# Two-layer attention and mixture-of-experts network over four batches

A Trainium2 kernel in Tile, and a series of changes to it. Each change is traced through the code, then its result is given.

The network runs `l0_xattn`, `l0_attn`, `l0_ffn`, `l1_xattn` and `l1_self` in turn on 1024 tokens of width 256 that stay in SBUF. In `l1_self` a loop over `i` handles one attention unit per step: TensorE forms scores into `sc` banks and, two units ahead, the scores for the maxima into `mx` banks, ScalarE takes the exponential, VectorE reduces, and `weigh` accumulates the output. The projections, normalisations, feed-forward layers and experts of each batch are generators (`before_first`, `after_first`, `after_second`) that `between` and `through` advance piece by piece between the attention steps. An estimated clock `now` and a lag per piece decide which generator may go next. Tile supplies the semaphores and the slots, and `manual_schedule()` surrounds the code that fixes the order of the interleaved work.

## The inputs

The reference program's inputs, by name, type and shape:

~~~text
x: float32 [4, 256, 256]
ctx_1024: float32 [4, 4096, 256]
mask_BxS2_bk0: bool [4, 4096]
L0_xattn_Wq_w: float32 [1024, 256]
L0_xattn_Wq_b: float32 [1024]
L0_xattn_out_w: float32 [256, 1024]
L0_xattn_out_b: float32 [256]
L0_attn_pos: float32 [511, 1, 256]
L0_attn_in_proj_weight: float32 [768, 256]
L0_attn_in_proj_bias: float32 [768]
L0_attn_pos_proj_weight: float32 [256, 256]
L0_attn_pos_proj_bias: float32 [256]
L0_attn_out_proj_weight: float32 [256, 256]
L0_attn_out_proj_bias: float32 [256]
L0_attn_r_w_bias: float32 [16, 16]
L0_attn_r_r_bias: float32 [16, 16]
L0_ffn_g_shared: float32 [256]
L0_ffn_W1_s: float32 [2, 256, 1024]
L0_ffn_b1_s: float32 [2, 1024]
L0_ffn_W2_s: float32 [2, 1024, 256]
L0_ffn_b2_s: float32 [2, 256]
L0_ffn_g_routed: float32 [256]
L0_ffn_W1_r: float32 [8, 256, 1024]
L0_ffn_b1_r: float32 [8, 1024]
L0_ffn_W2_r: float32 [8, 1024, 256]
L0_ffn_b2_r: float32 [8, 256]
L0_ffn_centroids: float32 [256, 8]
L1_xattn_Wq: float32 [256, 256]
L1_xattn_bq: float32 [256]
L1_xattn_Wkv: float32 [256, 512]
L1_xattn_bkv: float32 [512]
L1_xattn_Wo: float32 [256, 256]
L1_xattn_bo: float32 [256]
L1_attn_Wq: float32 [256, 256]
L1_attn_bq: float32 [256]
L1_attn_Wk: float32 [256, 256]
L1_attn_bk: float32 [256]
L1_attn_Wv: float32 [256, 256]
L1_attn_bv: float32 [256]
L1_attn_Wo: float32 [256, 256]
L1_attn_bo: float32 [256]
L1_attn_W1: float32 [256, 1024]
L1_attn_b1: float32 [1024]
L1_attn_W2: float32 [1024, 256]
L1_attn_b2: float32 [256]
L1_attn_g1: float32 [256]
L1_attn_beta1: float32 [256]
L1_attn_g2: float32 [256]
L1_attn_beta2: float32 [256]
L1_ffn_Wq: float32 [256, 256]
L1_ffn_bq: float32 [256]
L1_ffn_Wk: float32 [256, 256]
L1_ffn_bk: float32 [256]
L1_ffn_Wv: float32 [256, 256]
L1_ffn_bv: float32 [256]
L1_ffn_Wo: float32 [256, 256]
L1_ffn_bo: float32 [256]
L1_ffn_g1: float32 [256]
L1_ffn_be1: float32 [256]
L1_ffn_g2: float32 [256]
L1_ffn_be2: float32 [256]
L1_ffn_Wg: float32 [256, 8]
L1_ffn_bg: float32 [8]
L1_ffn_We: float32 [8, 256, 256]
L1_ffn_bexp: float32 [8, 256]
~~~

## The kernel

This version passes the check below. Parts that the changes do not touch are left out, as marked.

~~~python
from contextlib import ExitStack
import numpy as np
import concourse.bacc as bacc
import concourse.bass as bass
import concourse.tile as tile
from concourse import mybir
from concourse.bass_utils import run_bass_kernel_spmd
from concourse.masks import make_identity
F32 = mybir.dt.float32
U8 = mybir.dt.uint8
I32 = mybir.dt.int32
AF = mybir.ActivationFunctionType
ALU = mybir.AluOpType
AX = mybir.AxisListType
P = 128
B = 4
S = 256
NT = B * S
TT = NT // P
D = 256
DC = D // P
NK = 4096
H = 16
HD = D // H
G = 4
SLAB = 512
NS = NK // SLAB
KC = NK // P
FF = 1024
FC = FF // P
NE = 8
SLOT_TILES = (2 * NT + NE * (P - 1)) // P
EPS = 1e-5
EPS_RMS = float(np.finfo(np.float32).eps)
MASKED = -1e30
UNITS = 4
UNIT_MASK = (HD, 0)
UNIT_MAX = (HD + 1, 1)
VW = HD + 1
VC = 4
COLS = [
# ... lines 42 to 47 left out
ROWS = [
    ("x0_ob", D), ("a0_ob", D), ("x1_ob", D), ("a1_ob", D), ("a1_b2", D), ("f1_ob", D), ("f1_bg", NE),
]
CONSTS = [("pick", 4), ("heads", 8), ("before", NE * NE), ("below", P), ("bounds", NE), ("tiles", SLOT_TILES)]
def _at(table):
    out, n = {}, 0
    for name, width in table:
        out[name] = slice(n, n + width)
        n += width
    return out, n
COL_AT, N_COLS = _at(COLS)
ROW_AT, N_ROWS = _at(ROWS)
CONST_AT, N_CONSTS = _at(CONSTS)
class Net:
    def __init__(self, ctx, tc, a, out):
        self.tc, self.nc, self.a, self.out = tc, tc.nc, a, out
        nc = tc.nc
        pool = lambda name, bufs, **kw: ctx.enter_context(tc.tile_pool(name=name, bufs=bufs, **kw))
# ... lines 66 to 71 left out
        self.ident = self.const.tile([P, P], F32, name="ident")
        make_identity(nc, self.ident)
        self.cols = self.const.tile([P, N_COLS], F32, name="cols")
        self.consts = self.const.tile([P, N_CONSTS], F32, name="consts")
        nc.sync.dma_start(self.cols, a["cols"])
        nc.sync.dma_start(self.consts, a["consts"])
        self.ones = self.const.tile([1, P], F32, name="ones")
        nc.vector.memset(self.ones, 1.0)
        self.all_ones = self.const.tile([P, P], F32, name="all_ones")
        nc.vector.memset(self.all_ones, 1.0)
    def block(self, ctx, name, sc=(2, 2), mm=3):
        psum = bass.MemoryType.PSUM
        new = lambda n, bufs, **kw: ctx.enter_context(
            self.tc.tile_pool(name=f"{name}_{n}", bufs=bufs, reuse_waits="tile", **kw)
        )
        self.ps_sc = new("ps_sc", sc[0], space=psum)
        self.sc_banks = sc[1]
        self.ps_mm = new("ps_mm", mm, space=psum)
        self.ps_o = new("ps_o", 1, space=psum)
        self.act = new("sb", 1)
        return self.act
    def col(self, name, i=0):
        at = COL_AT[name].start + i
        return self.cols[:, at : at + 1]
    def row(self, name):
        at = ROW_AT[name]
        n = at.stop - at.start
        return self.load(self.act, name, [1, n], self.a["rows"][:, at])
    def konst(self, name):
        return self.consts[:, CONST_AT[name]]
    def name(self, what):
        self.n += 1
        return f"{what}_{self.n}"
    def mm_tile(self, what="mm"):
        return self.ps_mm.tile([P, 512], F32, tag="mm", name=self.name(what))
    def sc_tile(self, what="sc"):
        return self.ps_sc.tile([P, self.sc_banks, 512], F32, tag="sc", name=self.name(what))
    def load(self, pool, name, shape, src, tag=None, bufs=None):
        t = pool.tile(shape, F32, tag=tag or name, name=self.name(name), bufs=bufs)
        self.nc.sync.dma_start(t, src)
        return t
    def load_w(self, pool, name, tag=None, bufs=None):
        src = self.a[name]
        k, n = src.shape
        return self.load(pool, name, [P, k // P, n], src.rearrange("(k p) n -> p k n", p=P), tag, bufs)
    def evacuate(self, dst, src, bias=None):
        self.turn ^= 1
        if self.turn:
# ... lines 120 to 125 left out
        else:
            self.nc.scalar.activation(dst, src, AF.Identity, bias=bias)
    def contract(self, out, pairs, bias=None):
        nc = self.nc
        if bias is not None:
            pairs = [*pairs, (self.ones[:, : out.shape[0]], bias)]
        for i, (w, m) in enumerate(pairs):
            nc.tensor.matmul(out, w, m, start=i == 0, stop=i == len(pairs) - 1)
    def rsqrt_parts(self, v, eps):
        nc = self.nc
        shape = [P, v.shape[1]]
        new = lambda i, dtype=F32: self.small.tile(shape, dtype, tag=f"rs{i}", name=self.name(f"rs{i}"), bufs=3)
        ve, guess, t, r = new(0), new(1, I32), new(2), new(3)
        nc.vector.tensor_scalar(ve, v, eps, None, ALU.add)
        nc.vector.tensor_scalar(guess, ve.bitcast(I32), -0.5, float(0x5F3759DF), ALU.mult, ALU.add)
        nc.vector.tensor_scalar(ve, ve, -0.5, None, ALU.mult)
        last = guess.bitcast(F32)
        for i in range(3):
            nc.vector.tensor_mul(t, last, last)
            nc.vector.tensor_mul(t, t, ve)
            nc.vector.scalar_tensor_tensor(r, t, 1.5, last, op0=ALU.add, op1=ALU.mult)
            last = r
            if i == 0:
                yield
        yield r
    def rsqrt(self, v, eps):
        *_, r = self.rsqrt_parts(v, eps)
        return r
    def twice_normed(self, x, z, zn):
        nc = self.nc
        small = lambda what, shape: self.small.tile(shape, F32, tag=what, name=self.name(what))
# ... lines 157 to 178 left out
    def normed(self, x, out, tiles=range(TT)):
        nc = self.nc
        n = len(tiles)
        stats = self.small.tile([P, n, 6], F32, tag="bn", name=self.name("bn"))
        mv = self.small.tile([P, n, 2], F32, tag="mv", name=self.name("mv"))
        for k, i in enumerate(tiles):
            nc.vector.bn_stats(stats[:, k, :], x[:, i, :])
            nc.vector.bn_aggr(mv[:, k, :], stats[:, k, :])
        rstd = self.rsqrt(mv[:, :, 1], EPS)
        for k, i in enumerate(tiles):
            nc.vector.tensor_scalar(
                out[:, i, :], x[:, i, :], mv[:, k, 0:1], rstd[:, k : k + 1], ALU.subtract, ALU.mult
            )
        return out
    def tokens(self, what, pool=None, bufs=None):
        return (pool or self.act).tile([P, TT, D], F32, tag=what, name=self.name(what), bufs=bufs)
    def transposed(self, src, what, scale=None, shift=None, pool=None):
        nc = self.nc
        out = (pool or self.act).tile([P, DC, NT], F32, tag=what, name=self.name(what))
# ... lines 198 to 212 left out
    def top2(self, score, logit, pool=None):
# ... lines 214 to 217 left out
        more, same = (pool.tile(shape, F32, tag=f"top{i}", name=self.name(f"top{i}")) for i in range(2))
# ... lines 219 to 224 left out
        step = pool.tile([P, n, NE * NE], F32, tag="top2", name=self.name("top2"))
# ... lines 226 to 228 left out
        rank = pool.tile([P, n, NE], F32, tag="rank", name=self.name("rank"))
        nc.vector.tensor_reduce(rank, step.rearrange("p t (e j) -> p t e j", j=NE), AX.X, ALU.add)
        nc.vector.tensor_scalar(rank, rank, 2.0, None, ALU.is_lt)
        return rank
    def halves(self, dsts, ps, bias, m, scalar_only=False):
        nc = self.nc
        for half, dst in enumerate(dsts):
            b, own = self.col(bias, 2 * m + half), self.col("half", half)
            if half and not scalar_only:
                nc.vector.tensor_scalar(dst, ps, own, b, ALU.mult, ALU.add)
            else:
                nc.scalar.activation(dst, ps, AF.Identity, bias=b, scale=own)
    def output_row(self, w, value_bias, bias):
        ps = self.mm_tile("ob")
        pairs = [(self.col(value_bias, u), w[:, u, :]) for u in range(UNITS)]
# ... lines 244 to 247 left out
    def negated_maxima(self, pool):
        out = []
        for half in range(2):
            out.append(pool.tile([P, S // P, P], F32, tag=f"negm{half}", name=self.name("negm")))
            self.nc.gpsimd.memset(out[half], 0.0)
        return out
    def turned(self, ps, src):
        for t in range(S // P):
            self.nc.tensor.transpose(ps[:, t * P : (t + 1) * P], src[:, t, :], self.ident)
        return ps[:, :S]
    def sums(self, pool, acc, o):
# ... lines 259 to 264 left out
        rec = pool.tile([P, S // P, 4], F32, tag="rec", name=self.name("rec"), bufs=2)
        nc.vector.reciprocal(rec, ps.rearrange("p (t j) -> p t j", j=4))
        wide = pool.tile([P, S // P, P], F32, tag="wide", name=self.name("wide"), bufs=2)
# ... lines 268 to 270 left out
        return wide
    def project_out(self, ctx, w, row, i, into, first=0):
        ps = self.mm_tile("po")
        self.contract(ps[:, :D], [(ctx[:, u, i * P : (i + 1) * P], w[:, u, :]) for u in range(UNITS)], row)
        into(first + i, ps[:, :D])
    def l0_xattn(self, x):
        nc, a = self.nc, self.a
        with ExitStack() as ctx:
# ... lines 279 to 282 left out
            qT = pool.tile([P, 8, NT], F32, name="x0_qT")
# ... lines 284 to 293 left out
            for b in range(B):
                prod = self.sc_tile("gram")
                for n in range(4):
                    t = pool.tile([P, 8, D + 1], F32, tag="ctx", name=self.name("ctx"), bufs=3)
# ... lines 298 to 310 left out
                gram = pool.tile([P, DC, D + 1], F32, tag="gram", name=self.name("gram"), bufs=2)
                nc.vector.tensor_copy(gram, prod[:, :, : D + 1])
                gw = pool.tile([P, DC, 1024], F32, tag="gw", name=self.name("gw"), bufs=2)
# ... lines 314 to 319 left out
                sums = pool.tile([1, 2, 1024], F32, tag="sums", name=self.name("sums"), bufs=2)
# ... lines 321 to 328 left out
                kv = pool.tile([P, 8, P], F32, tag="kv", name=self.name("kv"), bufs=2)
# ... lines 330 to 342 left out
                for i in range(2 * b, 2 * b + 2):
# ... lines 344 to 351 left out
                    e = pool.tile([P, 2, 512], F32, tag="e", name=self.name("e"), bufs=2)
                    eh = e.rearrange(heads, d=64)
                    mx = self.small.tile([P, H], F32, tag="x0m", name=self.name("x0m"))
# ... lines 355 to 357 left out
                    sm = self.small.tile([P, H], F32, tag="x0s", name=self.name("x0s"))
# ... lines 359 to 361 left out
                    eT = pool.tile([P, 8, P], F32, tag="eT", name=self.name("eT"), bufs=2)
# ... lines 363 to 371 left out
    def l0_attn(self, x):
        nc, a = self.nc, self.a
        with ExitStack() as ctx:
# ... lines 375 to 379 left out
            bias = pool.tile([P, 4 * D], F32, name="a0_bias")
            nc.sync.dma_start(bias, a["a0_bias"].partition_broadcast(P))
            nc.vector.tensor_add(bias[:, :D], bias[:, :D], bias[:, 3 * D :])
            qrb = pool.tile([P, DC], F32, name="a0_qrb")
            nc.vector.tensor_add(qrb, self.cols[:, COL_AT["a0_qb"]], self.cols[:, COL_AT["a0_rr"]])
            NR = 2 * B - 1
            enc = pool.tile([P, DC, 8, NR], F32, name="a0_enc")
            pT = pool.tile([P, DC, NR], F32, name="a0_posT")
# ... lines 388 to 399 left out
            qrT = pool.tile([P, DC, NT], F32, name="a0_qrT")
# ... lines 401 to 406 left out
            qkv = pool.tile([P, TT, 3 * D], F32, name="a0_qkv")
            bd = pool.tile([P, TT, DC, 8 * NR], F32, name="a0_bd")
# ... lines 409 to 426 left out
            for half in range(2):
                own = qkv.rearrange("p (t f) n -> p t f n", f=2)[:, :, half, :]
                sc = pool.tile([P, B, H, B], F32, tag="sc0", name=self.name("sc0"), bufs=2)
                for t in range(B):
                    prod = pool.tile([P, B, D], F32, tag="prod", name=self.name("prod"), bufs=2)
# ... lines 432 to 440 left out
                m = self.small.tile([P, B * H], F32, tag="m0", name=self.name("m0"))
# ... lines 442 to 447 left out
                for t in range(B):
                    prod = pool.tile([P, B, D], F32, tag="prod", name=self.name("prod"), bufs=2)
# ... lines 450 to 466 left out
    def place(self, pool, kept, chosen, gates):
# ... lines 468 to 470 left out
        def new(shape, dtype=F32, into=pool):
            n[0] += 1
            return into.tile(shape, dtype, name=self.name(f"place{n[0]}"))
# ... lines 474 to 527 left out
        part = pool.tile(each, F32, tag="h", name=self.name("part"), bufs=2)
# ... lines 529 to 535 left out
    def l0_ffn(self, x):
        nc, a = self.nc, self.a
        with ExitStack() as ctx:
# ... lines 539 to 543 left out
            zero = pool.tile([P, D], F32, name="f0_zero")
# ... lines 545 to 548 left out
            gates = pool.tile([P, TT, NE + 2], F32, name="f0_gates")
            nc.gpsimd.memset(gates, 1.0)
            chosen = pool.tile([P, TT, NE], F32, name="f0_chosen")
            u = self.normed(x, self.tokens("xn"))
            w1_all, w2_all = (pool.tile([P, NE, DC * FF], F32, name=f"f0_w{n}_all") for n in (1, 2))
            with self.tc.tile_pool(name="f0_shared", bufs=1, reuse_waits="tile") as first:
                weights = {}
                def shared_weights(e):
                    weights[e] = (
                        self.load(first, "w1", [P, DC, FF], a["f0_W1_s"][e].rearrange("(k p) n -> p k n", p=P)),
                        self.load(first, "w2", [P, FC, D], a["f0_W2_s"][e].rearrange("(k p) n -> p k n", p=P)),
                    )
                shared_weights(0)
                uT = self.transposed(u, "xT", pool=first)
                score = first.tile([P, TT, NE], F32, name="f0_score")
# ... lines 564 to 568 left out
                logit = first.tile([P, TT, NE], F32, name="f0_logit")
# ... lines 570 to 574 left out
                total = self.small.tile([P, TT], F32, tag="total", name=self.name("total"))
# ... lines 576 to 579 left out
                ms = self.small.tile([P, TT], F32, tag="ms", name=self.name("ms"))
                for i in range(TT):
                    sq = first.tile([P, D], F32, tag="sq", name=self.name("sq"), bufs=2)
# ... lines 583 to 597 left out
                for i in range(TT):
                    ps = self.mm_tile("gT")
                    nc.tensor.transpose(ps[: NE + 2, :P], gates[:, i, :], self.ident)
                    gT = self.small.tile([NE + 2, P], F32, tag="gT", name=self.name("gT"))
# ... lines 602 to 605 left out
                for e in range(2):
# ... lines 607 to 619 left out
                    for n in range(4):
                        cols = slice(n * 256, (n + 1) * 256)
                        h = first.tile([P, FC, 256], F32, tag="h", name=self.name("h"), bufs=2)
# ... lines 623 to 633 left out
            tiles = ctx.enter_context(self.tc.tile_pool(name="f0_tiles", bufs=1, reuse_waits="tile"))
            w1_all, w2_all = (w.rearrange("p e n -> p (e n)") for w in (w1_all, w2_all))
            at, rT, hs, hT = {}, {}, {}, {}
            def take(t):
                src = tiles.tile([P, D], F32, tag="row", name=self.name("row"), bufs=4)
                nc.sync.dma_start(src, rows[t * P : (t + 1) * P, :])
                return src
            def turn_rows(t, src):
                ps = self.ps_o.tile([P, 512], F32, tag="o", name=self.name("rT"))
                for k in range(DC):
                    nc.tensor.transpose(ps[:, k * P : (k + 1) * P], src[:, k * P : (k + 1) * P], self.ident)
                rT[t] = tiles.tile([P, DC, P], F32, tag="rT", name=self.name("rT"), bufs=2)
# ... lines 646 to 649 left out
            def first_layer(t):
                at[t] = nc.tensor.value_load(where[0:1, t : t + 1], min_val=0, max_val=(NE - 1) * DC * FF)
                hs[t] = tiles.tile([P, FF], F32, tag="hs", name=self.name("hs"), bufs=2)
# ... lines 653 to 659 left out
            def turn_hidden(t):
                hT[t] = tiles.tile([P, FC, P], F32, tag="hT", name=self.name("hT"), bufs=2)
# ... lines 662 to 671 left out
            def second_layer(t):
                ps = self.mm_tile("ro")
                self.contract(ps[:, :D], [(hT[t][:, f, :], w2_all[:, bass.ds(at[t] + f * D, D)]) for f in range(FC)])
                y = tiles.tile([P, D], F32, tag="y", name=self.name("y"), bufs=2)
                nc.vector.tensor_copy(y, ps[:, :D])
                nc.sync.dma_start(results[t * P : (t + 1) * P, :], y)
# ... lines 678 to 691 left out
            for i in range(TT):
                for side in range(2):
                    y = tiles.tile([P, D], F32, tag="back", name=self.name("back"), bufs=4)
# ... lines 695 to 702 left out
    def l1_xattn(self, x, next_norms):
        nc, a = self.nc, self.a
        UN = B * UNITS
        STEPS = KC // 2
        ALL = UN * STEPS
        AHEAD = STEPS + 2
        HALF = NK // 2
        with ExitStack() as ctx:
# ... lines 711 to 713 left out
            masked = pool.tile([P, B * KC], U8, name="x1_masked")
            nc.sync.dma_start(masked, a["mask"])
            added = pool.tile([P, B * KC], F32, name="x1_added")
# ... lines 717 to 720 left out
            q = pool.tile([P, B, UNITS, S], F32, name="x1_q")
            negm = self.negated_maxima(pool)
            with self.tc.tile_pool(name="x1_in", bufs=1, reuse_waits="tile") as first:
# ... lines 724 to 735 left out
            main = ctx.enter_context(self.tc.tile_pool(name="x1_main", bufs=1, reuse_waits="tile"))
            kT, v, mx, qm, slabs = {}, {}, {}, {}, {}
            def columns(out, w, m, start):
                for j in range(4):
                    own = slice(32 * j, 32 * j + 32)
                    nc.tensor.matmul(out[own], w[:, own], m, start=start, stop=not start, tile_position=(0, 32 * j))
            def fetch(n):
                if n < len(loads):
                    b, s = loads[n][1], loads[n][-1]
                    t = main.tile([P, DC, SLAB], F32, tag="slab", name=self.name("slab"), bufs=3)
# ... lines 746 to 749 left out
            def bank(step, what):
                if step < -AHEAD:
                    return self.mm_tile(what)
                return self.ps_o.tile([P, 512], F32, tag="f", name=self.name(what))
            def project_k(step, b, m, s, k):
                slab = slabs["k", b, m, s]
                part, at = s // 4, s % 4 * SLAB
                if at == 0 and k == 0:
                    for half in range(2):
                        kT[b, 2 * m + half, part] = main.tile([P, HALF], F32, tag="kT", name=self.name("kT"), bufs=10)
# ... lines 760 to 771 left out
            def project_v(step, b, s, c):
                slab = slabs["v", b, s]
                if c == 0:
                    v[b, s] = t = main.tile([P, VC * H * VW + 32 - VW], F32, tag="v", name=self.name("v"), bufs=10)
# ... lines 776 to 796 left out
            def fill(step):
                if step in between:
                    item, i, n = between[step]
                    if i == 0:
                        fetch(n + 2)
                    (project_k if item[0] == "k" else project_v)(step, *item[1:], i)
            def close_maxima(un):
                b, u = divmod(un, UNITS)
                half = u % 2
                nm = negm[half]
                at = nm.rearrange("p t (j c) -> p t j c", c=32)[:, :, :, UNIT_MAX[half]]
                nc.vector.tensor_reduce(at, mx.pop(un), AX.X, ALU.max, negate=True)
            def turn_maxima(un):
                b, u = divmod(un, UNITS)
                qm[un] = main.tile([P, S], F32, tag="qm", name=self.name("qm"), bufs=2)
                nc.vector.tensor_add(qm[un], self.turned(self.mm_tile("nm"), negm[u % 2]), q[:, b, u, :])
            def into(i, ps):
                nc.vector.tensor_add(x[:, i, :], ps, x[:, i, :])
# ... lines 815 to 837 left out
            def rows(t, on, ahead, probs):
# ... lines 839 to 850 left out
                for j in sc:
                    probs[j] = main.tile([P, 512], F32, tag="probs", name=self.name("probs"), bufs=8)
                    nc.scalar.activation(probs[j], sc[j], AF.Exp, scale=0.25)
                for j in bd:
                    if un2 not in mx:
                        mx[un2] = main.tile([P, S // P, 4, NS], F32, tag="mx", name=self.name("mx"), bufs=2)
                    nc.vector.tensor_reduce(mx[un2][:, k2 % 2, j, k2 // 2 : k2 // 2 + 1], bd[j], AX.X, ALU.max)
            def weigh(t, probs, acc):
                un, k = divmod(t, STEPS)
                b, u = divmod(un, UNITS)
                for c in range(2):
                    chunk = 2 * k + c
                    for j in range(4):
                        at = (chunk % VC * H + 8 * (u // 2) + 4 * (u % 2) + j) * VW
                        nc.tensor.matmul(
                            acc[32 * j : 32 * j + 32, :S],
                            v[b, chunk // VC][:, at : at + 32],
                            probs[j][:, c * S : (c + 1) * S],
                            start=k == 0 and c == 0,
                            stop=k == STEPS - 1 and c == 1,
                            tile_position=(0, 32 * j),
                        )
            with self.tc.manual_schedule():
# ... lines 874 to 878 left out
                for t in range(-AHEAD, ALL + 2):
# ... lines 880 to 887 left out
                    if last:
                        if (t - 1) % STEPS == 0:
                            acc = self.ps_o.tile([P, 512], F32, tag="o", name=self.name("acc"))
                        weigh(t - 1, last, acc)
                        if t % STEPS == 0:
                            o = main.tile([P, S], F32, tag="osb", name=self.name("osb"), bufs=2)
# ... lines 894 to 902 left out
                    if rec is not None:
                        b, u = divmod(rec[0], UNITS)
                        nc.vector.tensor_mul(q[:, b, u, :], rec[1], self.turned(self.mm_tile("rec"), rec[2]))
                        rec = None
                        if u == UNITS - 1:
                            for i in range(S // P):
                                self.project_out(q[:, b], wo, ob, i, into, 2 * b)
                        if b == 0 and u == UNITS - 1:
                            norm = self.twice_normed(x[:, : S // P, :], *next_norms)
                    elif norm is not None:
                        norm = norm if next(norm, None) else None
                    if o is not None:
                        rec = (t // STEPS - 1, o, self.sums(main, acc, o))
                    last = probs
        return x
    def l1_self(self, x, out, first):
        nc, a = self.nc, self.a
        NB = S // P
        with ExitStack() as ctx:
            pool = self.block(ctx, "l1", sc=(2, 1), mm=2)
            def tile(tag, shape, bufs):
                return pool.tile(shape, F32, tag=tag, name=self.name(tag), bufs=bufs)
            names = ("a1_wq", "a1_wqs", "a1_wk", "a1_wks", "a1_wv")
# ... lines 926 to 930 left out
            we = pool.tile([P, DC, NE, D], F32, name="f1_we")
# ... lines 932 to 934 left out
            affine = pool.tile([P, 4, D], F32, name="f1_affine")
            nc.sync.dma_start(affine.rearrange("p a d -> p (a d)"), a["f1_affine"].partition_broadcast(P))
            negm = self.negated_maxima(pool)
            def bank(what):
                return self.ps_o.tile([P, 512], F32, tag="piece", name=self.name(what), bufs=2)
            own = lambda b: x[:, NB * b : NB * (b + 1), :]
            q, k, v, att, zs, rows = {}, {}, {}, {}, {}, {}
            def root(var):
                parts = self.rsqrt_parts(var, EPS)
                yield 0.0, 0.8, 0.0
                next(parts)
                yield 0.0, 1.4, 0.0
                return next(parts)
            def moments(src):
                stats = pool.tile([P, NB, 6], F32, tag="st", name=self.name("st"), bufs=3)
                mv = pool.tile([P, NB, 2], F32, tag="mo", name=self.name("mo"), bufs=3)
                for t in range(NB):
                    nc.vector.bn_stats(stats[:, t, :], src[:, t, :])
                    nc.vector.bn_aggr(mv[:, t, :], stats[:, t, :])
                r = yield from root(mv[:, :, 1])
                return mv, r
            def apply(src, mv, r, dst):
                for t in range(NB):
                    nc.vector.tensor_scalar(
                        dst[:, t, :], src[:, t, :], mv[:, t, 0:1], r[:, t : t + 1], ALU.subtract, ALU.mult
                    )
            def turn(src, scale=None, shift=None):
                ps = bank("tr")
                for c in range(DC):
                    for t in range(NB):
                        at = c * S + t * P
                        nc.tensor.transpose(ps[:, at : at + P], src[:, t, c * P : (c + 1) * P], self.ident)
                dst = tile("T", [P, DC, S], 3)
                if scale is None:
                    nc.scalar.copy(dst.rearrange("p c s -> p (c s)"), ps)
                else:
                    for c in range(DC):
                        nc.scalar.activation(
                            dst[:, c, :], ps[:, c * S : (c + 1) * S], AF.Identity,
                            bias=self.col(shift, c), scale=self.col(scale, c),
                        )
                return dst
            def values(key, w, xT):
                v[key] = t = tile("v", [P, NB, H, 32], 3)
                nc.gpsimd.memset(t[:, :, :, HD:], 0.0)
                nc.gpsimd.memset(t[:, :, :, HD : HD + 1], 1.0)
                ps = bank("v")
                for i in range(NB):
                    self.contract(ps[:, i * D : (i + 1) * D], [(xT[:, c, i * P : (i + 1) * P], w[:, c, :]) for c in range(DC)])
                nc.scalar.copy(t[:, :, :, :HD], ps.rearrange("p (i h d) -> p i h d", i=NB, d=HD))
            def heads(w, xT, m, ps):
                self.contract(ps, [(w[:, c, m * P : (m + 1) * P], xT[:, c, :]) for c in range(DC)])
            def rotated(dst, ws, biases, xT, m, one):
                ps = bank("ro")
                for i, w in enumerate(ws):
                    heads(w, xT, m, ps[:, i * S : (i + 1) * S])
                for half in range(2):
# ... lines 992 to 1001 left out
                    nc.gpsimd.tensor_add(dst[:, u, :], *ts)
            def projected(key, wo, row):
                ps = bank("po")
                for t in range(NB):
                    pairs = [(att[key][:, u, t * P : (t + 1) * P], wo[:, u, :]) for u in range(UNITS)]
                    self.contract(ps[:, t * D : (t + 1) * D], pairs, row)
                return ps
            flat = lambda t: t.rearrange("p t d -> p (t d)")
            def before_first(b):
                if b == 0:
                    zs[0, b], zn = first
                else:
                    z = zs[0, b] = tile("z", [P, NB, D], 5)
                    zn = tile("n", [P, NB, D], 3)
                    yield from self.twice_normed(own(b), z, zn)
                    yield 0.0, 0.8, 6.0
                zT = turn(zn, "a1_g1", "a1_be1")
                yield 0.5, 0.0, 2.0
                q[0, b], k[0, b] = (tile(n, [P, UNITS, S], 3) for n in "qk")
                for m in range(DC):
                    rotated(q[0, b], (wq1, wqs1), ("a1_bq", "a1_bqs"), zT, m, False)
                    yield 1.8, 2.0, 0.0
                    rotated(k[0, b], (wk1, wks1), ("a1_bk", "a1_bks"), zT, m, True)
                    yield 1.8, 2.0, 0.0
                values((0, b), wv1, zT)
                yield 1.8, 0.0, 4.0
            def after_first(b):
                if b == 0:
                    rows[0] = self.output_row(wo1, "a1_bv", "a1_ob")
                    yield 1.8, 0.0, 1.0
                ps = projected((0, b), wo1, rows[0])
                y = tile("y", [P, NB, D], 2)
                nc.vector.tensor_add(flat(y), ps, flat(zs.pop((0, b))))
                nc.gpsimd.tensor_add(flat(own(b)), flat(y), flat(own(b)))
                yield 4.4, 0.7, 0.0
                mv, r = yield from moments(y)
                yn = tile("n", [P, NB, D], 3)
                apply(y, mv, r, yn)
                yield 0.0, 1.5, 6.0
                yT = turn(yn, "a1_g2", "a1_be2")
                yield 0.5, 0.0, 2.0
                h = tile("h", [P, FC, S], 1)
                for f in range(0, FC, 2):
                    ps = bank("h1")
                    for i in range(2):
                        part = ps[:, i * S : (i + 1) * S]
                        self.contract(part, [(w1[:, c, (f + i) * P : (f + i + 1) * P], yT[:, c, :]) for c in range(DC)])
                    for i in range(2):
                        nc.scalar.activation(
                            h[:, f + i, :], ps[:, i * S : (i + 1) * S], AF.Relu, bias=self.col("a1_b1", f + i)
                        )
                    yield 1.8, 0.0, 0.0 if f + 2 < FC else 2.0
                ps = bank("h2")
                for t in range(NB):
                    self.contract(
                        ps[:, t * D : (t + 1) * D], [(h[:, f, t * P : (t + 1) * P], w2[:, f, :]) for f in range(FC)], b2
                    )
                    if t + 1 < NB:
                        yield 3.9, 0.0, 0.0
                nc.vector.tensor_add(flat(own(b)), ps, flat(own(b)))
                yield 3.9, 0.7, 0.0
                z = zs[1, b] = tile("z", [P, NB, D], 5)
                mv, r = yield from moments(own(b))
                apply(own(b), mv, r, z)
                yield 0.0, 1.5, 6.0
                zT = turn(z)
                yield 0.5, 0.0, 2.0
                q[1, b], k[1, b] = (tile(n, [P, UNITS, S], 3) for n in "qk")
                for w, bias, dst in ((wq2, "f1_bq", q[1, b]), (wk2, "f1_bk", k[1, b])):
                    ps = bank("ph")
                    for m in range(DC):
                        heads(w, zT, m, ps[:, m * S : (m + 1) * S])
                    for m in range(DC):
                        self.halves([dst[:, 2 * m + i, :] for i in range(2)], ps[:, m * S : (m + 1) * S], bias, m)
                    yield 1.8, 0.8, 0.0
                values((1, b), wv2, zT)
                yield 1.8, 0.0, 2.0
            def after_second(b):
# ... lines 1080 to 1084 left out
                nc.scalar.copy(flat(o), ps)
                both = lambda n: affine[:, n, :].unsqueeze(1).to_broadcast([P, NB, D])
                def affine_norm(src, n, residual, dst):
                    mv, r = yield from moments(src)
                    nc.gpsimd.tensor_tensor(residual, residual, both(n + 1), ALU.add)
                    apply(src, mv, r, src)
                    yield 0.0, 1.5, 0.0
                    nc.vector.tensor_tensor(src, src, both(n), ALU.mult)
                    nc.gpsimd.tensor_tensor(dst, src, residual, ALU.add)
                y = tile("y", [P, NB, D], 2)
                yield 4.4, 0.0, 0.0
                yield from affine_norm(o, 0, zs.pop((1, b)), y)
                yield 0.0, 0.7, 7.0
                yT = turn(y)
                nc.gpsimd.tensor_tensor(own(b), own(b), y, ALU.add)
                yield 0.5, 0.0, 2.0
                ps = bank("gl")
                for t in range(NB):
                    self.contract(
                        ps[:, t * NE : (t + 1) * NE], [(yT[:, c, t * P : (t + 1) * P], wg[:, c, :]) for c in range(DC)], bg
                    )
                small = lambda what, shape: tile(what, shape, 2)
                logits, prob, m = small("gl", [P, NB, NE]), small("gp", [P, NB, NE]), small("gm", [P, NB])
                nc.vector.tensor_copy(logits, ps[:, : NB * NE].rearrange("p (t e) -> p t e", e=NE))
# ... lines 1109 to 1118 left out
                yield 0.0, 3.0, 6.0
                def pair(n, new):
                    t, e = n % NB, n // NB * 2
                    ps = new("we")
                    w = we[:, :, e : e + 2, :].rearrange("p c e n -> p c (e n)")
                    self.contract(ps, [(yT[:, c, t * P : (t + 1) * P], w[:, c, :]) for c in range(DC)])
                    return ps
                early = []
                if b == B - 1:
                    sc_bank = lambda what: self.sc_tile(what)[:, 0, :]
                    early = [pair(n, new) for n, new in enumerate((sc_bank, sc_bank, self.mm_tile, self.mm_tile))]
                ps = bank("gT")
                for t in range(NB):
                    nc.tensor.transpose(ps[:NE, t * P : (t + 1) * P], gates[:, t, :], self.ident)
                gT = pool.tile([NE, S], F32, tag="gT2", name=self.name("gT"), bufs=1)
                nc.scalar.copy(gT, ps[:NE, :S])
                yield 0.5, 0.0, 1.5
                moe, other = (tile(n, [P, NB, D], 2) for n in ("moe", "moe2"))
                ps = bank("be")
                for t in range(NB):
                    nc.tensor.matmul(ps[:, t * D : (t + 1) * D], gT[:, t * P : (t + 1) * P], be, start=True, stop=True)
                nc.scalar.copy(flat(moe), ps)
                yield 1.0, 0.0, 0.0
                for n in range(NE):
                    t, e = n % NB, n // NB * 2
                    ps = early.pop(0) if early else pair(n, bank)
                    nc.vector.scalar_tensor_tensor(
                        moe[:, t, :], ps[:, :D], gates[:, t, e : e + 1], moe[:, t, :], op0=ALU.mult, op1=ALU.add
                    )
                    gate = gates[:, t, e + 1 : e + 2]
                    if e == 0:
                        nc.scalar.activation(other[:, t, :], ps[:, D:], AF.Copy, scale=gate)
                    else:
                        part = tile("part", [P, D], 2)
                        nc.scalar.activation(part, ps[:, D:], AF.Copy, scale=gate)
                        nc.gpsimd.tensor_add(other[:, t, :], other[:, t, :], part)
                    yield 1.8, 0.5, 0.0
                nc.vector.tensor_add(flat(moe), flat(moe), flat(other))
                yield 0.0, 0.7, 0.0
                yield from affine_norm(moe, 2, own(b), own(b))
                nc.sync.dma_start(out[:, NB * b : NB * (b + 1), :], own(b))
                yield 0.0, 0.7, 0.0
            now, tasks = [0.0], []
            def begin(work, key):
                tasks.append([work, now[0], key])
            def piece(task):
                try:
                    work, vector, lag = next(task[0])
                    now[0] += work
                    task[1] = now[0] + lag
                    return work, vector
                except StopIteration:
                    tasks.remove(task)
                    return 0.0, 0.0
            def between(time):
                work = vector = 0.0
                while work < time and vector < 3.0:
                    ready = [t for t in tasks[:3] if t[1] <= now[0]]
                    if not ready:
                        break
                    took = piece(ready[0])
                    work, vector = work + took[0], vector + took[1]
            def through(key):
                while any(t[2] == key for t in tasks):
                    ready = [t for t in tasks[:3] if t[1] <= now[0]]
                    if ready:
                        piece(next((t for t in ready if t[2] == key), ready[0]))
                    else:
                        now[0] = min(t[1] for t in tasks[:3])
            UN = 2 * B * UNITS
            where = lambda i: ((i // (B * UNITS), i // UNITS % B), i % UNITS)
            qm, probs, accs, os, recs = {}, {}, {}, {}, {}
            def quad(i, low):
                on = (0, 1) if low else (2, 3)
                others = (2, 3) if low else (0, 1)
                i2 = i + 2
                sc = {j: self.sc_tile()[:, 0, :] for j in on} if 0 <= i < UN else {}
                bd = {j: self.mm_tile("mx") for j in others} if i2 < UN else {}
                on_rows = lambda j: slice(32 * j, 32 * j + 32)
                for c in range(NB):
                    for j in sc:
                        key, u = where(i)
                        nc.tensor.matmul(
                            sc[j][:, c * S : (c + 1) * S], k[key][on_rows(j), u, c * P : (c + 1) * P], qm[i][on_rows(j), :],
                            start=True, stop=True,
                        )
                    for j in bd:
                        key, u = where(i2)
                        nc.tensor.matmul(
                            bd[j][:, c * S : (c + 1) * S], q[key][on_rows(j), u, c * P : (c + 1) * P], k[key][on_rows(j), u, :],
                            start=True, stop=True,
                        )
                for j in sc:
                    probs[i, j] = tile("probs", [P, 512], 8)
                    nc.scalar.activation(probs[i, j], sc[j], AF.Exp, scale=0.25)
                for j in bd:
                    nc.vector.tensor_reduce(
                        negm[i2 % 2][:, :, 32 * j + UNIT_MAX[i2 % 2]],
                        bd[j].rearrange("p (t s) -> p t s", s=S), AX.X, ALU.max, negate=True,
                    )
                now[0] += 1.07
            def weigh(i):
                key, u = where(i)
                acc = accs[i] = self.ps_o.tile([P, 512], F32, tag="o", name=self.name("acc"))
                for c in range(NB):
                    for j in range(4):
                        nc.tensor.matmul(
                            acc[32 * j : 32 * j + 32, :S],
                            v[key][:, c, 4 * u + j, :],
                            probs.pop((i, j)) [:, c * S : (c + 1) * S] if c == NB - 1 else probs[i, j][:, c * S : (c + 1) * S],
                            start=c == 0,
                            stop=c == NB - 1,
                            tile_position=(0, 32 * j),
                        )
                os[i] = tile("osb", [P, S], 3)
                nc.scalar.copy(os[i], acc[:, :S])
                now[0] += 1.0
            with self.tc.manual_schedule():
                for b in range(B - 1):
                    begin(before_first(b), ("first", b))
                through(("first", 0))
                for i in range(-2, UN + 4):
                    if i + 2 < UN:
                        (side, b), u = where(i + 2)
                        if u == 0:
                            through(("first", b) if side == 0 else ("mid", b))
                    quad(i, True)
                    ps = self.ps_o.tile([P, 512], F32, tag="f", name=self.name("nm"))
                    if 0 <= i + 1 < UN:
                        maxima = self.turned(ps, negm[(i + 1) % 2])
                    if 0 <= i - 3 < UN:
                        shares = self.turned(ps[:, S:], recs.pop(i - 3))
                    if 0 <= i + 1 < UN:
                        key, u = where(i + 1)
                        qm[i + 1] = tile("qm", [P, S], 2)
                        nc.vector.tensor_add(qm[i + 1], maxima, q[key][:, u, :])
                    if 0 <= i - 3 < UN:
                        key, u = where(i - 3)
                        if u == 0:
                            att[key] = tile("att", [P, UNITS, S], 2)
                        nc.vector.tensor_mul(att[key][:, u, :], os.pop(i - 3), shares)
                    if 0 <= i - 2 < UN:
                        recs[i - 2] = self.sums(pool, accs.pop(i - 2), os[i - 2])
                    now[0] += 1.0
                    if 0 <= i - 3 < UN:
                        (side, b), u = where(i - 3)
                        if u == UNITS - 1:
                            begin(after_first(b) if side == 0 else after_second(b), ("mid" if side == 0 else "last", b))
                            tasks[-1][1] += 1.0
                    between(5.0)
                    quad(i, False)
                    if 0 <= i - 1 < UN:
                        weigh(i - 1)
                    if i == UNITS:
                        begin(before_first(B - 1), ("first", B - 1))
                    between(5.0)
                while tasks:
                    through(tasks[0][2])
BLOCKS = ["l0_xattn", "l0_attn", "l0_ffn"]
def build(tc, a, out):
    nc = tc.nc
    with ExitStack() as ctx:
        net = Net(ctx, tc, a, out)
        x = net.tokens("x", net.res)
        tiled = lambda ap: ap.rearrange("(t p) d -> p t d", p=P)
        nc.sync.dma_start(x, tiled(a["x"]))
        for block in BLOCKS:
            x = getattr(net, block)(x)
        early = ctx.enter_context(tc.tile_pool(name="early", bufs=1))
        first = [early.tile([P, S // P, D], F32, name=n) for n in ("z_first", "zn_first")]
        net.l1_xattn(x, first)
        net.l1_self(x, tiled(out), first)
def _heads_rows(w):
    out = np.zeros((H, 32, w.shape[1]), w.dtype)
    out[:, :HD] = w.reshape(H, HD, w.shape[1])
    return out.reshape(H * 32, w.shape[1])
def _heads_col(b):
    out = np.zeros((H, 32), b.dtype)
    out[:, :HD] = b.reshape(H, HD)
    return out.reshape(G, P).T
def _pairs(w):
    return w.reshape(*w.shape[:-1], -1, 2)[..., ::-1].reshape(w.shape)
def _col(b):
    return b.reshape(-1, P).T
# ... lines 1303 to 1327 left out
def _unit_cols(w):
    order = [8 * m + 4 * half + j for m in range(DC) for j in range(4) for half in range(2)]
    return w.reshape(w.shape[0], H, HD)[:, order].reshape(w.shape)
# ... lines 1331 to 1338 left out
def _halves():
    out = np.zeros((4, 2, HD, 2), np.float32)
    out[:, 0, :, 0] = out[:, 1, :, 1] = 1.0
    return out.reshape(P, 2)
# ... lines 1343 to 1401 left out
def kernel(**inputs):
    nc = bacc.Bacc("TRN2", target_bir_lowering=False, num_devices=1)
    arrays, a = {}, {}
    for name, v in _arrays({k: np.asarray(v) for k, v in inputs.items()}).items():
        v = np.ascontiguousarray(v)
        arrays[f"in_{name}"] = v
        a[name] = nc.dram_tensor(f"in_{name}", v.shape, mybir.dt.from_np(v.dtype), kind="ExternalInput").ap()
    out = nc.dram_tensor("out_x", (NT, D), F32, kind="ExternalOutput").ap()
# ... lines 1410 to 1414 left out
~~~

## The check

Each version is built for the chip and then run in the instruction-level simulator with its race detector on. The run must end, and the outputs must be finite and agree with the reference within bounds. A version can fail by a data race (a PSUM bank conflict among them), a semaphore race, a deadlock, NaN or inf, wrong values, a read of memory that it has not written, or a refusal by the build. The simulator fills memory that was never written with NaN and refuses most reads of bytes that still belong to an earlier tile. Tile gives a tile its slot at its first write; tiles of one tag take their slots in the order in which the code first writes them, while other ready work may be reordered; a deadlock over slots is found when the kernel is built.

## Change 1, to the kernel above

~~~diff
--- before.py
+++ after.py
@@ -919,7 +919,7 @@
         nc, a = self.nc, self.a
         NB = S // P
         with ExitStack() as ctx:
-            pool = self.block(ctx, "l1", sc=(2, 1), mm=2)
+            pool = self.block(ctx, "l1", sc=(2, 1), mm=3)
             def tile(tag, shape, bufs):
                 return pool.tile(shape, F32, tag=tag, name=self.name(tag), bufs=bufs)
             names = ("a1_wq", "a1_wqs", "a1_wk", "a1_wks", "a1_wv")
@@ -939,24 +939,21 @@
                 return self.ps_o.tile([P, 512], F32, tag="piece", name=self.name(what), bufs=2)
             own = lambda b: x[:, NB * b : NB * (b + 1), :]
             q, k, v, att, zs, rows = {}, {}, {}, {}, {}, {}
-            def root(var):
-                parts = self.rsqrt_parts(var, EPS)
-                yield 0.0, 0.8, 0.0
-                next(parts)
-                yield 0.0, 1.4, 0.0
-                return next(parts)
-            def moments(src):
+            def normed(src, dst):
                 stats = pool.tile([P, NB, 6], F32, tag="st", name=self.name("st"), bufs=3)
                 mv = pool.tile([P, NB, 2], F32, tag="mo", name=self.name("mo"), bufs=3)
+                shift = pool.tile([P, NB], F32, tag="sh", name=self.name("sh"), bufs=3)
                 for t in range(NB):
                     nc.vector.bn_stats(stats[:, t, :], src[:, t, :])
                     nc.vector.bn_aggr(mv[:, t, :], stats[:, t, :])
-                r = yield from root(mv[:, :, 1])
-                return mv, r
-            def apply(src, mv, r, dst):
+                parts = self.rsqrt_parts(mv[:, :, 1], EPS)
+                next(parts)
+                yield 0.0, 1.9, 0.0
+                r = next(parts)
+                nc.vector.scalar_tensor_tensor(shift, mv[:, :, 0], -1.0, r, op0=ALU.mult, op1=ALU.mult)
                 for t in range(NB):
-                    nc.vector.tensor_scalar(
-                        dst[:, t, :], src[:, t, :], mv[:, t, 0:1], r[:, t : t + 1], ALU.subtract, ALU.mult
+                    nc.scalar.activation(
+                        dst[:, t, :], src[:, t, :], AF.Identity, bias=shift[:, t : t + 1], scale=r[:, t : t + 1]
                     )
             def turn(src, scale=None, shift=None):
                 ps = bank("tr")
@@ -1034,10 +1031,9 @@
                 nc.vector.tensor_add(flat(y), ps, flat(zs.pop((0, b))))
                 nc.gpsimd.tensor_add(flat(own(b)), flat(y), flat(own(b)))
                 yield 4.4, 0.7, 0.0
-                mv, r = yield from moments(y)
                 yn = tile("n", [P, NB, D], 3)
-                apply(y, mv, r, yn)
-                yield 0.0, 1.5, 6.0
+                yield from normed(y, yn)
+                yield 0.0, 1.5, 5.0
                 yT = turn(yn, "a1_g2", "a1_be2")
                 yield 0.5, 0.0, 2.0
                 h = tile("h", [P, FC, S], 1)
@@ -1061,9 +1057,8 @@
                 nc.vector.tensor_add(flat(own(b)), ps, flat(own(b)))
                 yield 3.9, 0.7, 0.0
                 z = zs[1, b] = tile("z", [P, NB, D], 5)
-                mv, r = yield from moments(own(b))
-                apply(own(b), mv, r, z)
-                yield 0.0, 1.5, 6.0
+                yield from normed(own(b), z)
+                yield 0.0, 1.5, 5.0
                 zT = turn(z)
                 yield 0.5, 0.0, 2.0
                 q[1, b], k[1, b] = (tile(n, [P, UNITS, S], 3) for n in "qk")
@@ -1072,8 +1067,8 @@
                     for m in range(DC):
                         heads(w, zT, m, ps[:, m * S : (m + 1) * S])
                     for m in range(DC):
-                        self.halves([dst[:, 2 * m + i, :] for i in range(2)], ps[:, m * S : (m + 1) * S], bias, m)
-                    yield 1.8, 0.8, 0.0
+                        self.halves([dst[:, 2 * m + i, :] for i in range(2)], ps[:, m * S : (m + 1) * S], bias, m, True)
+                    yield 1.8, 0.0, 0.0
                 values((1, b), wv2, zT)
                 yield 1.8, 0.0, 2.0
             def after_second(b):
@@ -1085,10 +1080,9 @@
                 nc.scalar.copy(flat(o), ps)
                 both = lambda n: affine[:, n, :].unsqueeze(1).to_broadcast([P, NB, D])
                 def affine_norm(src, n, residual, dst):
-                    mv, r = yield from moments(src)
                     nc.gpsimd.tensor_tensor(residual, residual, both(n + 1), ALU.add)
-                    apply(src, mv, r, src)
-                    yield 0.0, 1.5, 0.0
+                    yield from normed(src, src)
+                    yield 0.0, 1.5, 1.5
                     nc.vector.tensor_tensor(src, src, both(n), ALU.mult)
                     nc.gpsimd.tensor_tensor(dst, src, residual, ALU.add)
                 y = tile("y", [P, NB, D], 2)
@@ -1126,7 +1120,7 @@
                 early = []
                 if b == B - 1:
                     sc_bank = lambda what: self.sc_tile(what)[:, 0, :]
-                    early = [pair(n, new) for n, new in enumerate((sc_bank, sc_bank, self.mm_tile, self.mm_tile))]
+                    early = [pair(n, new) for n, new in enumerate((sc_bank, sc_bank, self.mm_tile, self.mm_tile, self.mm_tile))]
                 ps = bank("gT")
                 for t in range(NB):
                     nc.tensor.transpose(ps[:NE, t * P : (t + 1) * P], gates[:, t, :], self.ident)
@@ -1172,7 +1166,7 @@
                     return 0.0, 0.0
             def between(time):
                 work = vector = 0.0
-                while work < time and vector < 3.0:
+                while work < time and vector < work + 1.8:
                     ready = [t for t in tasks[:3] if t[1] <= now[0]]
                     if not ready:
                         break
@@ -1182,7 +1176,8 @@
                 while any(t[2] == key for t in tasks):
                     ready = [t for t in tasks[:3] if t[1] <= now[0]]
                     if ready:
-                        piece(next((t for t in ready if t[2] == key), ready[0]))
+                        work, vector = piece(next((t for t in ready if t[2] == key), ready[0]))
+                        now[0] += max(0.0, vector - work)
                     else:
                         now[0] = min(t[1] for t in tasks[:3])
             UN = 2 * B * UNITS
@@ -1243,7 +1238,7 @@
                         if u == 0:
                             through(("first", b) if side == 0 else ("mid", b))
                     quad(i, True)
-                    ps = self.ps_o.tile([P, 512], F32, tag="f", name=self.name("nm"))
+                    ps = bank("nm")
                     if 0 <= i + 1 < UN:
                         maxima = self.turned(ps, negm[(i + 1) % 2])
                     if 0 <= i - 3 < UN:
~~~

This change gives `ps_mm` a third bank, puts the `nm` tile on the `piece` tag, moves the normalisation apply step to `nc.scalar.activation`, lengthens `early` to five and retunes the pacing. Two things are to be checked: whether a `piece` slot is free for `bank("nm")` whenever generators hold banks across a `yield`, and whether the five `early` tiles each have their own `sc` or `mm` bank until popped.

The `nm` tile lives from `self.turned` to the `tensor_add` into `qm[i + 1]` and the `tensor_mul` into `att[key]`. Both are traced before `between(5.0)`, so no generator piece falls inside its life. Of the printed `bank` tiles only `h2` outlives a `yield`, at `yield 3.9, 0.0, 0.0`. `after_first` generators are begun four iterations apart, the older comes first in `ready`, its open `h2` has lag 0.0 and so keeps it ready, and the younger must sit out lags of 5.0 and 2.0 before it writes `h`. One `h2` is therefore open at a time, and the other of the two `piece` slots serves `nm`.

`early` is filled only for `b == B - 1`, begun at `i = UN + 2`. The last `sc` tiles belong to `quad(UN - 1, False)` and the last `mx` tiles to `quad(UN - 3, False)`, whose readers are already traced. Two `sc` and three `mm` slots hold the five tiles; later pairs use `bank`. The Trainium skill's page "PSUM — Partial Sum Buffer" gives eight banks, and `sc` 2, `mm` 3, `piece` 2 and `o` 1 make eight.

Verdict: it passes the check.

Result: the version passed the check.

## Change 2, to the kernel above

~~~diff
--- before.py
+++ after.py
@@ -1265,15 +1265,14 @@
                         if u == UNITS - 1:
                             begin(after_first(b) if side == 0 else after_second(b), ("mid" if side == 0 else "last", b))
                             tasks[-1][1] += 1.0
-                    between(5.0)
+                    between(4.5 if i < UN else 1.5)
                     quad(i, False)
                     if 0 <= i - 1 < UN:
                         weigh(i - 1)
                     if i == UNITS:
                         begin(before_first(B - 1), ("first", B - 1))
-                    between(5.0)
-                while tasks:
-                    through(tasks[0][2])
+                    between(4.5 if i < UN else 1.5)
+                through(None)
 BLOCKS = ["l0_xattn", "l0_attn", "l0_ffn"]
 def build(tc, a, out):
     nc = tc.nc
~~~

This change shortens the `between` budgets, more so once `i` reaches `UN`, and replaces the closing `while tasks` loop with one call `through(None)`. Two things are to be checked: whether every task left after the loop over `i` runs to its end, its `dma_start` to `out` included, and whether under the new pacing each slot of `q`, `k`, `v` and `h` is released before its next first write.

`through(None)` loops `while any(t[2] == key for t in tasks)`. Every key is a tuple such as `("last", b)`, so the first test is false and the call returns without running a piece. `after_second(b)` is begun at `i = 4b + 22`: 26, 30 and 34 for batches 1 to 3, and the loop ends at 35. Each has lags of 7.0, 2.0, 3.0, 6.0 and 1.5, then eight pairs of work 1.8, before its `dma_start`. Batch 1, served behind batch 0, is still in its lags when `i` reaches `UN`. From there `between(1.5)` stops after one pair, and fewer than eight calls are left once the lags end. Batches 2 and 3 are further behind.

The slots of `q`, `k`, `v` and `h` are not disturbed. Their last first writes end with `through(("mid", 3))` at `i = 26`. Below `UN`, the `after_first` sums 4.4, 3.6 and 3.9 lie under both 4.5 and 5.0, and 5.4 and 7.8 over both.

Three generators are dropped before `nc.sync.dma_start(out[:, NB * b : NB * (b + 1), :], own(b))`, so three quarters of `out` stay unwritten and read as NaN.

Verdict: it produces NaN or inf.

Result: the version produced NaN or inf.

~~~text
output 0 (4, 256, 256): relative error nan (under 2e-2 is asked for); farthest at (1, 0, 0): nan for -0.39608800411224365; 196608 of 262144 elements are not finite
~~~

## Change 3, on top of change 1

This one passes the check and is taken as given; a later change starts from it.

~~~diff
--- before.py
+++ after.py
@@ -1124,7 +1124,7 @@
                 ps = bank("gT")
                 for t in range(NB):
                     nc.tensor.transpose(ps[:NE, t * P : (t + 1) * P], gates[:, t, :], self.ident)
-                gT = pool.tile([NE, S], F32, tag="gT2", name=self.name("gT"), bufs=1)
+                gT = pool.tile([NE, S], F32, tag="gT2", name=self.name("gT"), bufs=2)
                 nc.scalar.copy(gT, ps[:NE, :S])
                 yield 0.5, 0.0, 1.5
                 moe, other = (tile(n, [P, NB, D], 2) for n in ("moe", "moe2"))
@@ -1154,29 +1154,32 @@
                 yield 0.0, 0.7, 0.0
             now, tasks = [0.0], []
             def begin(work, key):
-                tasks.append([work, now[0], key])
+                tasks.append([work, now[0], key, 0])
             def piece(task):
                 try:
                     work, vector, lag = next(task[0])
                     now[0] += work
-                    task[1] = now[0] + lag
+                    task[1], task[3] = now[0] + lag, task[3] + 1
                     return work, vector
                 except StopIteration:
                     tasks.remove(task)
                     return 0.0, 0.0
+            def ready():
+                late = lambda t: t[2] in (("last", B - 2), ("last", B - 1)) and t[3] > 8
+                return sorted((t for t in tasks[:3] if t[1] <= now[0]), key=late)
             def between(time):
                 work = vector = 0.0
                 while work < time and vector < work + 1.8:
-                    ready = [t for t in tasks[:3] if t[1] <= now[0]]
-                    if not ready:
+                    first = next(iter(ready()), None)
+                    if first is None:
                         break
-                    took = piece(ready[0])
+                    took = piece(first)
                     work, vector = work + took[0], vector + took[1]
             def through(key):
-                while any(t[2] == key for t in tasks):
-                    ready = [t for t in tasks[:3] if t[1] <= now[0]]
-                    if ready:
-                        work, vector = piece(next((t for t in ready if t[2] == key), ready[0]))
+                while any(t[2] == key or key is None for t in tasks):
+                    choice = ready()
+                    if choice:
+                        work, vector = piece(next((t for t in choice if t[2] == key), choice[0]))
                         now[0] += max(0.0, vector - work)
                     else:
                         now[0] = min(t[1] for t in tasks[:3])
@@ -1260,15 +1263,14 @@
                         if u == UNITS - 1:
                             begin(after_first(b) if side == 0 else after_second(b), ("mid" if side == 0 else "last", b))
                             tasks[-1][1] += 1.0
-                    between(5.0)
+                    between(4.5 if i < UN else 1.5)
                     quad(i, False)
                     if 0 <= i - 1 < UN:
                         weigh(i - 1)
                     if i == UNITS:
                         begin(before_first(B - 1), ("first", B - 1))
-                    between(5.0)
-                while tasks:
-                    through(tasks[0][2])
+                    between(4.5 if i < UN else 1.5)
+                through(None)
 BLOCKS = ["l0_xattn", "l0_attn", "l0_ffn"]
 def build(tc, a, out):
     nc = tc.nc
~~~

## Change 4, to the kernel above

~~~diff
--- before.py
+++ after.py
@@ -1180,11 +1180,12 @@
                     work, vector = work + took[0], vector + took[1]
             def through(key):
                 while any(t[2] == key for t in tasks):
-                    ready = [t for t in tasks[:3] if t[1] <= now[0]]
+                    at = next(i for i, t in enumerate(tasks) if t[2] == key)
+                    ready = [t for t in tasks[: at + 1] if t[1] <= now[0]]
                     if ready:
-                        piece(next((t for t in ready if t[2] == key), ready[0]))
+                        piece(ready[0])
                     else:
-                        now[0] = min(t[1] for t in tasks[:3])
+                        now[0] = min(t[1] for t in tasks[: at + 1])
             UN = 2 * B * UNITS
             where = lambda i: ((i // (B * UNITS), i // UNITS % B), i % UNITS)
             qm, probs, accs, os, recs = {}, {}, {}, {}, {}
~~~

This change makes `through` consider only the tasks up to and including the one with the wanted key, and run the earliest ready one instead of preferring that key. Two things are to be checked: whether the new order lets each `h` and `piece` slot be released before another generator needs it, and whether `q`, `k` and `v` for a key are written before `quad` and `weigh` read them.

`through` is called for `("first", b)` at `i = 4b - 2` (batch 0 also before the loop) and for `("mid", b)` at `i = 4b + 14`. Tasks are appended at the end and leave when done, so the wanted task, if still there, is the oldest each time and `tasks[: at + 1]` holds one generator. Interleaving happens only in `between`, which is unchanged and takes the oldest ready task. An unhindered `after_first` with `b > 0`, begun at `i`, waits out its 6.0 lag, turns and writes `h` at `i + 2`, and traces both `h2` contractions at `i + 3`. The next one is begun at `i + 4` and has its own 6.0 and 2.0 lags before `h`. The single `h` slot is released first. Of the printed `bank` tiles only `h2` keeps a `piece` slot across a `yield`, so the second slot serves the rest.

`through` returns only when no task has the key. It stands before `quad(i, True)`, the first reader of the key of unit `i + 2`; `weigh` comes later. `("first", 3)` is begun at `i = 4` for `i = 10`, and `("mid", b)` at `4b + 6` for `4b + 14`. All three tiles are written before they are read.

Verdict: it passes the check.

Result: the version passed the check.

## Change 5, on top of change 3

~~~diff
--- before.py
+++ after.py
@@ -919,7 +919,7 @@
         nc, a = self.nc, self.a
         NB = S // P
         with ExitStack() as ctx:
-            pool = self.block(ctx, "l1", sc=(2, 1), mm=3)
+            pool = self.block(ctx, "l1", sc=(2, 1), mm=2)
             def tile(tag, shape, bufs):
                 return pool.tile(shape, F32, tag=tag, name=self.name(tag), bufs=bufs)
             names = ("a1_wq", "a1_wqs", "a1_wk", "a1_wks", "a1_wv")
~~~

This change sets the `mm` count of the `l1` block from three back to two and leaves the rest of the kernel as it is. Two things are to be checked: whether every tile in `early` can get a bank before the first of them is read, and whether the `mx` tiles of `quad` and the tile of `output_row` can share two `mm` slots in the traced order.

For `b == B - 1` the `early` list calls `pair` five times in one piece: `sc_bank` twice, `self.mm_tile` three times. `sc` has two slots and `mm` now has two. The first two tiles fill `sc`, the third and fourth fill `mm`, and the fifth pair's first matmul in `contract` needs one more `mm` slot. A slot comes back only when the third or fourth tile has been read, after `early.pop(0)` at `n = 2` or `3`. The VectorE read of each updates `moe`, which is filled from `bank("be")`. The matmuls into that bank are traced behind the fifth pair under `manual_schedule()`, and the Trainium skill's page "TensorE: Matmul & The Clock Gate" keeps MATMULs in program order. The fifth pair's matmul waits for a slot, the slot for a read, the read for `moe`, and `moe` for TensorE, which stands at the fifth pair's matmul.

Each `quad` call with `i + 2 < UN` takes two `mx` tiles and traces both `tensor_reduce` reads before it returns. The row from `output_row` enters `contract` as a matmul operand, and TensorE cannot read PSUM, so that row is not its `mm` tile. That place holds; the circle is in `early`.

Verdict: it deadlocks.

Result: the version deadlocked.

~~~text
DeadlockException: Deadlock detected!
Tile we_5239_20604 (needed by I-20605, InstMatmult from kernel.py::133) is waiting for a slot of tag 'mm' of pool 'l1_ps_mm' (bufs=2); all of that tag's slots are held by we_5237_20598, we_5238_20601.
If the tiles on a line above must be live at the same time, raise bufs= for their tag or give some of them another tag.
  line 1407, in kernel: with tile.TileContext(nc) as tc:
~~~
